# A change to a kernel

A Trainium2 kernel in raw Bass. Each change is traced through the code before it is run; then its result is given, and at the end why.

## The inputs

From the reference program:

~~~python
kernel_name = 'mk_cond_resid_d4_seqx_r4_f9c2e6'
~~~

The reference program's inputs, by name, type and shape:

~~~text
x: float32 [2, 1024, 256]
cond_64: float32 [2, 64]
fside_16xSxS_0: float32 [16, 1024, 1024]
mask_BxS_bf1: bool [2, 1024]
mask_BxS_bk0: bool [2, 1024]
L0_cond_wt: float32 [8, 256]
L0_cond_wg: float32 [8, 64]
L0_cond_w_gate: float32 [8, 256, 128]
L0_cond_w_up: float32 [8, 256, 128]
L0_cond_w_down: float32 [8, 128, 256]
L0_cond_sw_gate: float32 [256, 256]
L0_cond_sw_up: float32 [256, 256]
L0_cond_sw_down: float32 [256, 256]
L1_cond_g_norm: float32 [256]
L1_cond_Wq: float32 [256, 1024]
L1_cond_Wkv: float32 [256, 128]
L1_cond_q_scale: float32 [64]
L1_cond_k_scale: float32 [64]
L1_cond_null_attn_bias: float32 [16]
L1_cond_w0: float32 [1, 256]
L1_cond_b0: float32 [256]
L1_cond_g0: float32 [256]
L1_cond_w1: float32 [256, 256]
L1_cond_b1: float32 [256]
L1_cond_g1: float32 [256]
L1_cond_w2: float32 [256, 16]
L1_cond_b2: float32 [16]
L1_cond_Wout: float32 [1024, 256]
L1_cond_g_out: float32 [256]
L2_cond_g_in: float32 [256]
L2_cond_null_attn_bias: float32 [16]
L2_cond_Wq: float32 [256, 1024]
L2_cond_Wkv: float32 [256, 128]
L2_cond_Wo: float32 [1024, 256]
L2_cond_g_out: float32 [256]
L3_cond_g_norm: float32 [256]
L3_cond_Wq: float32 [256, 1024]
L3_cond_Wkv: float32 [256, 128]
L3_cond_q_scale: float32 [64]
L3_cond_k_scale: float32 [64]
L3_cond_null_attn_bias: float32 [16]
L3_cond_w0: float32 [1, 256]
L3_cond_b0: float32 [256]
L3_cond_g0: float32 [256]
L3_cond_w1: float32 [256, 256]
L3_cond_b1: float32 [256]
L3_cond_g1: float32 [256]
L3_cond_w2: float32 [256, 16]
L3_cond_b2: float32 [16]
L3_cond_Wout: float32 [1024, 256]
L3_cond_g_out: float32 [256]
~~~

## The kernel

This version passes the check below. Parts that the changes do not touch are left out, as marked.

~~~python
from contextlib import ExitStack, contextmanager
from itertools import count
import numpy as np
import concourse.bass as bass
from concourse import mybir
F32 = mybir.dt.float32
FR = mybir.dt.float32r
U8 = mybir.dt.uint8
U32 = mybir.dt.uint32
ALU = mybir.AluOpType
ACT = mybir.ActivationFunctionType
AX = mybir.AxisListType
P = 128
B, S, D = 2, 1024, 256
NT = S // P
NTT = B * NT
KD = D // P
H, DH = 16, 64
# ... lines 19 to 22 left out
BANK = 512
# ... lines 24 to 41 left out
    def __init__(self, eng, sem, start=0):
        self.eng, self.sem, self.start, self.n = eng, sem, start, 0
    def step(self, instruction):
        instruction.then_inc(self.sem, 1)
        self.n += 1
    def settle(self):
        self.eng.wait_ge(self.sem, self.start + self.n)
# ... lines 49 to 53 left out
def start(eng, sems, marks, *names):
    for name in names:
        eng.sem_inc(sems[name], marks[name])
# ... lines 57 to 60 left out
        def sb(name, shape, dt=F32):
            return stack.enter_context(nc.sbuf_tensor(f"{name}_{serial}", shape, dt))
# ... lines 63 to 67 left out
def f32(ap):
    return ap.bitcast(F32)
# ... lines 70 to 74 left out
def moe_route(nc, t, x, wt_t, cond_t, wg_t):
    names = ["x_in", "w_in", "x_tr", "x_hi", "x_lo", "w_hl", "logits", "dve", "exp_in", "exp_out"]
    with tensors(nc) as (sb, ps):
# ... lines 78 to 92 left out
        tr = [ps(f"route_tr{n}", [P, KD * P]) for n in range(2)]
        lp = ps("route_lp", [P, NTT, E])
        with Phase(nc, t, names) as (block, s):
# ... lines 96 to 108 left out
            def _(eng):
                eng.wait_ge(s["w_in"], 80)
                eng.wait_ge(s["x_in"], 64)
                for n in range(NTT):
                    if n >= 2:
                        eng.wait_ge(s["x_lo"], n - 1)
                    for k in range(KD):
                        last = eng.transpose(tr[n % 2][:, k * P:(k + 1) * P],
# ... lines 117 to 127 left out
            def _(eng):
                for n in range(NTT):
                    eng.wait_ge(s["x_tr"], n + 1)
                    eng.activation(t["xt_h"][:, :, n * P:(n + 1) * P],
                                   tr[n % 2][:].rearrange("p (k i) -> p k i", k=KD), ACT.Copy).then_inc(s["x_hi"], 1)
# ... lines 133 to 135 left out
            def _(eng):
# ... lines 137 to 141 left out
                own.step(eng.tensor_tensor(wt_l[:], wt[:], f32(wt_h[:]), ALU.subtract))
                eng.tensor_copy(cond_b[:], cond[:].unsqueeze(2).to_broadcast([G, B, P])).then_inc(s["w_hl"], 1)
                for n in range(NTT):
                    eng.wait_ge(s["x_hi"], n + 1)
                    eng.tensor_tensor(t["xt_l"][:, :, n * P:(n + 1) * P],
                                      tr[n % 2][:].rearrange("p (k i) -> p k i", k=KD),
                                      f32(t["xt_h"][:, :, n * P:(n + 1) * P]), ALU.subtract).then_inc(s["x_lo"], 1)
                eng.wait_ge(s["logits"], 1)
                own.step(eng.tensor_scalar(logits[:], lp[:], 0.5, None, ALU.mult))
# ... lines 151 to 156 left out
                eng.tensor_tensor(shifted[:], logits[:], top[:, :, 0:1].to_broadcast([P, NTT, E]),
                                  ALU.subtract).then_inc(s["exp_in"], 1)
# ... lines 159 to 161 left out
                iota = t["iota"][:].unsqueeze(1).to_broadcast([P, NTT, E])
                own.step(eng.tensor_tensor(chosen[:], iota, top_f[:, :, 0:1].to_broadcast([P, NTT, E]), ALU.is_equal))
                own.step(eng.tensor_tensor(other[:], iota, top_f[:, :, 1:2].to_broadcast([P, NTT, E]), ALU.is_equal))
                own.settle()
                own.step(eng.tensor_tensor(chosen[:], chosen[:], other[:], ALU.add))
                eng.wait_ge(s["exp_out"], 1)
                def normalize(eps):
                    own.step(eng.tensor_reduce(total[:], score[:], AX.X, ALU.add))
                    own.settle()
                    if eps:
                        own.step(eng.tensor_scalar(total[:], total[:], eps, None, ALU.add))
# ... lines 173 to 176 left out
                own.step(eng.tensor_tensor(score[:], score[:], inv[:].unsqueeze(2).to_broadcast([P, NTT, E]), ALU.mult))
                own.settle()
                own.step(eng.tensor_tensor(score[:], score[:], chosen[:], ALU.mult))
# ... lines 180 to 183 left out
                own.step(eng.tensor_tensor(t["expert_w"][:, 0:E, :].rearrange("p e n -> p n e"), score[:],
                                           inv[:].unsqueeze(2).to_broadcast([P, NTT, E]), ALU.mult))
                own.settle()
def moe_experts(nc, t, w_gate, w_up, w_down):
# ... lines 188 to 193 left out
    with tensors(nc) as (sb, ps):
# ... lines 195 to 209 left out
        with Phase(nc, t, names) as (block, s):
# ... lines 211 to 258 left out
            def _(eng):
                start(eng, s, marks, "slope", "hid_hi")
                with eng.Fori(0, NU // PAR) as it:
                    turn = Turns(s, it, marks)
                    def slope_of(c):
                        turn.wait(eng, "gu", c + 1)
                        turn.wait(eng, "hidden", c - 1)
                        eng.activation(slope[:, c % 2, :], gate[c % 2][:], ACT.Copy, scale=0.01).then_inc(s["slope"], 1)
                    slope_of(0)
                    for c in range(TURN):
# ... lines 269 to 272 left out
                        eng.activation(hid_h[:, c % 2, :], hid[:, c % 2, :], ACT.Copy).then_inc(s["hid_hi"], 1)
            @block.gpsimd
            def _(eng):
                start(eng, s, marks, "hid_lo")
                with eng.Fori(0, NU // PAR) as it:
                    turn = Turns(s, it, marks)
                    for c in range(TURN):
                        turn.wait(eng, "hid_hi", c + 1)
                        eng.tensor_tensor(hid_l[:, c % 2, :], hid[:, c % 2, :], f32(hid_h[:, c % 2, :]),
                                          ALU.subtract).then_inc(s["hid_lo"], 1)
            @block.vector
            def _(eng):
                start(eng, s, marks, "w_split", "hidden", "added")
                with eng.Fori(0, NU // PAR) as it:
                    turn = Turns(s, it, marks)
                    own = Own(eng, s["dve"], it * marks["dve"])
                    def split(q):
# ... lines 290 to 295 left out
                        eng.tensor_tensor(wl[:, q, :], raw[:, q, :], f32(wh[:, q, :]), ALU.subtract
                                          ).then_inc(s["w_split"], 1)
                    def add_down(c):
# ... lines 299 to 301 left out
                        for i in range(TPC):
                            n = (c % NC) * TPC + i
                            last = eng.scalar_tensor_tensor(t["x"][:, n, :], down[c % 2][:, i, :], unit_w[:, q, n:n + 1],
                                                            t["x"][:, n, :], ALU.mult, ALU.add)
                        last.then_inc(s["added"], 1)
                    split(0)
                    for c in range(TURN):
# ... lines 309 to 316 left out
                        eng.tensor_tensor(hid[:, c % 2, :], leaky[:, c % 2, :], up[c % 2][:], ALU.mult
# ... lines 318 to 321 left out
def relative_bias(nc, t, w):
    names = ["in", "dve", "act_in", "act_out", "tr", "tr_free", "tr_hi", "mm", "pool_in", "pool_out", "out"]
    NS = 2
    with tensors(nc) as (sb, ps):
# ... lines 326 to 338 left out
        tr = [ps(f"rb_tr{n}", [P, KD * P]) for n in range(2)]
        mm = ps("rb_mm", [P, NT, D])
        with Phase(nc, t, names) as (block, s):
# ... lines 342 to 357 left out
            def _(eng):
# ... lines 359 to 366 left out
                for full, hi, lo in ((w1, w1h, w1l), (w2, w2h, w2l)):
                    own.step(eng.tensor_tensor(lo[:], full[:], f32(hi[:]), ALU.subtract))
                for n in range(NT):
                    own.step(eng.scalar_tensor_tensor(h[:, n, :], vec["w0"][:], t["dist"][:, n:n + 1], vec["b0"][:],
                                                      ALU.mult, ALU.add))
                for layer in range(NS):
                    g = vec[f"g{layer}"]
                    if layer:
                        eng.wait_ge(s["mm"], 1)
                        own.step(eng.tensor_tensor(h[:], mm[:], vec["b1"][:].unsqueeze(1).to_broadcast([P, NT, D]),
                                                   ALU.add))
# ... lines 378 to 384 left out
                    eng.tensor_scalar(rstd[:], mv[:, :, 1], EPS, None, ALU.add).then_inc(s["act_in"], 1)
# ... lines 386 to 388 left out
                    for n in range(NT):
                        own.step(eng.tensor_scalar(h[:, n, :], h[:, n, :], mv[:, n, 0:1], rstd[:, n:n + 1],
                                                   ALU.subtract, ALU.mult))
                    own.settle()
                    eng.tensor_tensor(h[:], h[:], g[:].unsqueeze(1).to_broadcast([P, NT, D]), ALU.mult
                                      ).then_inc(s["act_in"], 1)
                    eng.wait_ge(s["act_out"], 2 * layer + 2)
                    own.step(eng.tensor_scalar(e[:], e[:], 1.0, None, ALU.add))
# ... lines 397 to 399 left out
                    eng.tensor_tensor(h[:], h[:], e[:], ALU.mult).then_inc(s["pool_out"], 1)
                    for n in range(NT):
                        eng.wait_ge(s["tr_hi"], NT * layer + n + 1)
                        eng.tensor_tensor(htl[:, :, n * P:(n + 1) * P], tr[n % 2][:].rearrange("p (k i) -> p k i", k=KD),
                                          f32(hth[:, :, n * P:(n + 1) * P]), ALU.subtract).then_inc(s["tr_free"], 1)
                eng.wait_ge(s["mm"], 2)
                eng.tensor_scalar(brow[:, 0:S], mm[0:H, 0:S // D, :].rearrange("p a b -> p (a b)"), b2[:], None, ALU.add
                                  ).then_inc(s["out"], 1)
            @block.scalar
            def _(eng):
                for layer in range(NS):
                    eng.wait_ge(s["act_in"], 2 * layer + 1)
                    eng.activation(rstd[:], rstd[:], ACT.Sqrt).then_inc(s["act_out"], 1)
                    eng.wait_ge(s["act_in"], 2 * layer + 2)
                    eng.activation(e[:], h[:], ACT.Exp, scale=-1.0).then_inc(s["act_out"], 1)
                    for n in range(NT):
                        if layer and n == 0:
                            eng.wait_ge(s["mm"], 1)
                        eng.wait_ge(s["tr"], NT * layer + n + 1)
                        eng.activation(hth[:, :, n * P:(n + 1) * P], tr[n % 2][:].rearrange("p (k i) -> p k i", k=KD),
                                       ACT.Copy).then_inc(s["tr_hi"], 1)
            @block.tensor
            def _(eng):
                for layer in range(NS):
                    eng.wait_ge(s["pool_out"], layer + 1)
                    for n in range(NT):
                        if NT * layer + n >= 2:
                            eng.wait_ge(s["tr_free"], NT * layer + n - 1)
                        for k in range(KD):
                            last = eng.transpose(tr[n % 2][:, k * P:(k + 1) * P], h[:, n, k * P:(k + 1) * P],
                                                 t["ident"][:])
                        last.then_inc(s["tr"], 1)
# ... lines 432 to 445 left out
def layer_weights(nc, t, w, cond, normed):
    names = ["in", "dve", "act", "fold", "null_mm", "pool"]
    with tensors(nc) as (sb, ps):
# ... lines 449 to 455 left out
        qs = sb("lw_qs", [P, DH])
        ss = sb("lw_ss", [P, 1])
        v0 = sb("lw_v0", [P, 1])
        v0m = sb("lw_v0m", [P, NPAIR * H])
        vps = ps("lw_vps", [H, D])
        n_in = 16 * (9 + 2 * normed)
        with Phase(nc, t, names) as (block, s):
            @block.sync
            def _(eng):
                def load(dst, src):
                    eng.dma_start(dst, src).then_inc(s["in"], 16)
                load(wq[:], w["Wq"].rearrange("(k p) n -> p k n", p=P))
                load(wx[:, :, 0:2 * DH], w["Wkv"].rearrange("(k p) n -> p k n", p=P))
                load(gain[:], w["g_norm"])
                load(k0[:], rows(cond[0, :]))
                for c in range(2):
                    load(v0[c * DH:(c + 1) * DH, :], cond[1, :].rearrange("(d o) -> d o", o=1))
                if normed:
                    load(t["kscale"][:], rows(w["k_scale"]))
                    load(qs[:], rows(w["q_scale"]))
                load(t["null_bias"][:], rows(w["null_attn_bias"]))
                load(t["gain_out"][:], rows(w["g_out"]))
                load(wo[:], w["Wout"].rearrange("(a p) n -> p a n", p=P))
                eng.wait_ge(s["in"], n_in)
            @block.vector
            def _(eng):
                own = Own(eng, s["dve"])
                own.step(eng.memset(v0m[:], 0.0))
                eng.wait_ge(s["in"], n_in)
                own.settle()
                for c in range(2):
                    last = eng.tensor_copy(v0m[c * DH:(c + 1) * DH, c:c + (H + 2) * (NPAIR - 1) + 1:H + 2],
                                           v0[c * DH:(c + 1) * DH, :].to_broadcast([DH, NPAIR]))
                last.then_inc(s["fold"], 1)
                for k in range(KD):
                    own.step(eng.tensor_scalar(wq[:, k, :], wq[:, k, :], gain[:, k:k + 1], None, ALU.mult))
                    own.step(eng.tensor_scalar(wx[:, k, 0:2 * DH], wx[:, k, 0:2 * DH], gain[:, k:k + 1], None, ALU.mult))
                if normed:
                    own.step(eng.scalar_tensor_tensor(t["kscale"][:], t["kscale"][:], 8.0, qs[:], ALU.mult, ALU.mult))
                    own.step(eng.tensor_tensor(k0n[:], k0[:], k0[:], ALU.mult))
                    own.settle()
                    own.step(eng.tensor_reduce(ss[:], k0n[:], AX.X, ALU.add))
                    own.settle()
                    eng.sem_inc(s["pool"], 1)
                    eng.wait_ge(s["act"], 1)
                    own.step(eng.tensor_scalar(ss[:], ss[:], 1e-12, None, ALU.max))
                    own.settle()
                    own.step(eng.reciprocal(ss[:], ss[:]))
                    own.settle()
                    own.step(eng.scalar_tensor_tensor(k0n[:], k0[:], ss[:, 0:1], t["kscale"][:], ALU.mult, ALU.mult))
                else:
                    own.step(eng.tensor_scalar(k0n[:], k0[:], DH ** -0.5, None, ALU.mult))
                own.settle()
                for k in range(KD):
                    own.step(eng.tensor_tensor(prod[:, k, :].rearrange("p (h d) -> p h d", h=H),
                                               wq[:, k, :].rearrange("p (h d) -> p h d", h=H),
                                               k0n[:].unsqueeze(1).to_broadcast([P, H, DH]), ALU.mult))
                own.settle()
                for k in range(KD):
                    own.step(eng.tensor_reduce(wx[:, k, 2 * DH:], prod[:, k, :].rearrange("p (h d) -> p h d", h=H),
                                               AX.X, ALU.add))
                own.settle()
                for full, hi in ((wq, "wq_h"), (wx, "wx_h"), (wo, "wo_h")):
                    own.step(eng.tensor_copy(t[hi][:], full[:]))
                own.settle()
                for full, hi, lo in ((wq, "wq_h", "wq_l"), (wx, "wx_h", "wx_l"), (wo, "wo_h", "wo_l")):
                    own.step(eng.tensor_tensor(t[lo][:], full[:], f32(t[hi][:]), ALU.subtract))
                eng.wait_ge(s["null_mm"], 1)
                own.step(eng.tensor_copy(t["null_out"][:], vps[:]))
                own.settle()
            @block.scalar
            def _(eng):
                if normed:
                    eng.wait_ge(s["pool"], 1)
                    eng.activation(ss[:], ss[:], ACT.Sqrt).then_inc(s["act"], 1)
            @block.tensor
            def _(eng):
                eng.wait_ge(s["in"], n_in)
                eng.wait_ge(s["fold"], 1)
                for a in range(NPAIR):
                    last = eng.matmul(vps[:], v0m[:, a * H:(a + 1) * H], wo[:, a, :], start=a == 0, stop=a == NPAIR - 1)
                last.then_inc(s["null_mm"], 1)
def project(nc, t, b, mask, normed):
    names = ["mask_in", "dve", "var", "std", "xn", "xtr", "xt_hi", "xt_lo", "q", "kv", "q_copy", "kv_copy", "sumsq",
# ... lines 540 to 545 stand in the diff
        xb = sb("pj_xb", [P, NT, D])
        stats = sb("pj_stats", [P, NT, 6])
# ... lines 548 to 554 stand in the diff
        ss = sb("pj_ss", [P, 2, H + 1])
        kn = sb("pj_kn", [P, DH])
        nul = sb("pj_nul", [P, H])
        qhl = sb("pj_qhl", [P, 2, H, 2 * DH], FR)
        khl = sb("pj_khl", [P, 2, 2 * P], FR)
        qt = sb("pj_qt", [P, 2, H, P], FR)
        xtr = ps("pj_xtr", [P, BANK])[:, 0:KD * P]
        qps = [ps(f"pj_q{n}", [P, H * DH]) for n in range(2)]
        kvp = ps("pj_kv", [P, BANK])
        trs = [ps(f"pj_tr{n}", [P, NG * P]) for n in range(2)]
        with Phase(nc, t, names) as (block, s):
            @block.sync
            def _(eng):
                eng.dma_start(mask8[:], mask[bass.ds(b, 1), :, :].rearrange("o p t -> p (o t)")
                              ).then_inc(s["mask_in"], 16)
                for n in range(NT):
                    eng.wait_ge(s["out"], GR * (n + 1))
                    eng.dma_start(t["q_dram"][:, :, n * P:(n + 1) * P].rearrange("h p i -> p h i"), f32(qt[:, n % 2, :, :])
                                  ).then_inc(s[f"store{n % 2}"], 16)
                eng.wait_ge(s["mask_in"], 16)
                eng.wait_ge(s["store0"], 16 * NT // 2)
                eng.wait_ge(s["store1"], 16 * NT // 2)
            @block.tensor
            def _(eng):
                def x_transpose(n):
                    eng.wait_ge(s["xn"], n + 1)
                    if n:
                        eng.wait_ge(s["xt_lo"], n)
                    for k in range(KD):
                        last = eng.transpose(xtr[:, k * P:(k + 1) * P], xb[:, n, k * P:(k + 1) * P], t["ident"][:])
                    last.then_inc(s["xtr"], 1)
# ... lines 586 to 592 stand in the diff
                            last = three_products(eng, qps[n % 2][:, c * BANK:(c + 1) * BANK], left[k],
                                                  [t[x][:, k, c * BANK:(c + 1) * BANK] for x in ("wq_h", "wq_l")],
                                                  k == 0, k == KD - 1)
                    last.then_inc(s["q"], 1)
                    if n:
                        eng.wait_ge(s["kv_copy"], n)
                    for k in range(KD):
                        last = three_products(eng, kvp[:, 0:2 * DH + H], left[k], [t[x][:, k, :] for x in ("wx_h", "wx_l")],
                                              k == 0, k == KD - 1)
                    last.then_inc(s["kv"], 1)
                def head_transposes(n):
                    for g in range(GR):
                        m = n * GR + g
                        if g == 0:
                            eng.wait_ge(s["k_ready"], n + 1)
                            blocks = [khl[:, n % 2, c * P:(c + 1) * P] for c in range(2)]
                        else:
                            eng.wait_ge(s["q_lo"], n + 1)
                            blocks = [qhl[:, n % 2, (g - 1) * NG + c, :] for c in range(NG)]
                        if m >= 2:
                            eng.wait_ge(s["out"], m - 1)
                        for c, block in enumerate(blocks):
# ... lines 615 to 627 stand in the diff
                if m:
                    eng.wait_ge(s["out"], m)
                if g == 0:
                    copy(t["k_hh"][:, n * P:(n + 1) * P], trs[m % 2][:, 0:P])
                    copy(t["k_lp"][:, n * P:(n + 1) * P], trs[m % 2][:, P:2 * P]).then_inc(s["out"], 1)
                else:
                    if n >= 2:
                        eng.wait_ge(s[f"store{n % 2}"], 16 * (n // 2))
                    copy(qt[:, n % 2, (g - 1) * NG:g * NG, :].rearrange("p h i -> p (h i)"), trs[m % 2][:]
                         ).then_inc(s["out"], 1)
            @block.vector
            def _(eng):
                own = Own(eng, s["dve"])
                for tile in (0, 1):
                    own.step(eng.memset(f32(khl[:, tile, P:2 * P]), 0.0))
                own.step(eng.tensor_copy(xb[:], t["x"][:, bass.ds(b * NT, NT), :]))
                eng.wait_ge(s["mask_in"], 16)
                own.step(eng.tensor_copy(pen[:], mask8[:]))
                own.settle()
                own.step(eng.tensor_scalar(pen[:], pen[:], BIG, -BIG, ALU.mult, ALU.add))
                for n in range(NT):
                    own.step(eng.bn_stats(stats[:, n, :], xb[:, n, :]))
                own.settle()
                for n in range(NT):
                    own.step(eng.bn_aggr(mv[:, n, :], stats[:, n, :]))
                own.settle()
                eng.tensor_scalar(rstd[:], mv[:, :, 1], EPS, None, ALU.add).then_inc(s["var"], 1)
                eng.wait_ge(s["std"], 1)
                own.step(eng.reciprocal(rstd[:], rstd[:]))
                own.settle()
                for n in range(NT):
                    eng.tensor_scalar(xb[:, n, :], xb[:, n, :], mv[:, n, 0:1], rstd[:, n:n + 1],
                                      ALU.subtract, ALU.mult).then_inc(s["xn"], 1)
                def x_low(n):
# ... lines 662 to 697 stand in the diff
                        eng.wait_ge(s["tr"], GR * (n - 2) + 1)
                    own.settle()
                    own.step(eng.tensor_copy(khl[:, c, 0:DH], kn[:]))
                    own.step(eng.tensor_copy(khl[:, c, DH:2 * DH], kn[:]))
                    own.step(eng.tensor_copy(khl[:, c, 3 * DH:3 * DH + 1], pen[:, n:n + 1]))
                    own.step(eng.scalar_tensor_tensor(t["neg_null"][:, n, :], nul[:], -1.0, t["null_bias"][:],
                                                      ALU.mult, ALU.subtract))
# ... lines 705 to 719 stand in the diff
                    return eng.activation(out, in_, ACT.Copy)
                eng.wait_ge(s["var"], 1)
                eng.activation(rstd[:], rstd[:], ACT.Sqrt).then_inc(s["std"], 1)
                def x_high(n):
# ... lines 724 to 759 stand in the diff
    GU = 8
    NGRP = U // GU
    TURNS = NPAIR // HP
    NBIAS = 4
    VSTEPS = 4
    SKEW = VSTEPS + 1
    toeplitz = bias is None
    n_bias = HP * 2 if toeplitz else U
    pieces, starts = [], []
    for u in range(U):
        n = (u // 2) % NT + 1
        starts.append(len(pieces))
        pieces += [(at, min(4, n - at)) for at in range(0, n, 4)]
    NPC = len(pieces)
    assert NPC % 2 == 0 and U % NBIAS == 0 and NGRP % 2 == 0
    def first(u):
        return u // U * NPC + starts[u % U]
    marks = dict(qk=U, biased=U, exp=U, tr=NPC, ev_a=NPC // 2, ev_d=NPC // 2, pv=NGRP, null_d=NGRP, null_e=NGRP,
                 inv_b=NGRP, bc=NGRP, bc_s=NGRP, out=NGRP, diag=U, nulls=HP, sums=3 * NGRP)
    names = list(marks) + ["q0", "q1", "ones", "gate"] + [f"bias{n}" for n in range(NBIAS)]
    NARROW = BANK - P
    def weights_at(g, j):
        full = 4 * (g % 2)
        return min(j, full) * BANK + max(0, j - full) * NARROW
    def unit(u):
        tile = (u // 2) % NT
        return u % U // (2 * NT), tile, u % 2, (tile + 1) * P
    def run(eng, step):
        def steps(it, at, to, has):
            for u in range(at, to):
                step(it, u, has)
        def peeled(it):
            return lambda n, per: 0 <= it * per + n < TURNS * per
        steps(-1, U - 2, U + SKEW, peeled(-1))
        with eng.Fori(0, TURNS - 1) as it:
            steps(it, SKEW, U + SKEW, lambda n, per: True)
        steps(TURNS - 1, SKEW, U + SKEW, peeled(TURNS - 1))
    with tensors(nc) as (sb, ps):
        q_hl = sb("at_q_hl", [P, HP, 2, S], FR)
        q_h1 = sb("at_q_h1", [P, HP, 2, S], FR)
        bt = sb("at_bias", [P, NBIAS, S])
        neg = sb("at_neg", [P, 2, S])
        prob = sb("at_prob", [P, 2, S])
        pt = [sb(f"at_pt{n}", [P, 2, 4 * n * BANK + 3 * NARROW + BANK]) for n in range(2)]
        nmax, rsum, nd, p0, inv = (sb(f"at_{n}", [P, 2, GU]) for n in ("nmax", "rsum", "nd", "p0", "inv"))
        inv_b = sb("at_inv_b", [P, GU, DH])
        bc_s = sb("at_bc_s", [P, BANK])
        nn = sb("at_nn", [P, NT, 2 * HP])
        s_ps = [ps(f"at_s{n}", [P, S]) for n in range(2)]
        t_ps = [ps(f"at_t{n}", [P, BANK]) for n in range(2)]
        o_ps = ps("at_o", [P, BANK])
        b_ps = ps("at_b", [P, BANK])
        def evacuate(eng, turn, u, n, copy, parity, name):
            m = first(u) + n
            if m >= first(u + 1) or m % 2 != parity:
                return
            turn.wait(eng, "tr", m + 1)
            turn.wait(eng, "pv", u // GU - 1)
            at, blocks = pieces[m % NPC]
            col = ((u // 2) % 4) * P
            g = u // GU % 2
            here = weights_at(g, at) + col
            one = pt[g][:, u % 2, here:here + P]
            pitch = BANK if at < 4 * g else NARROW
            copy(bass.AP(one.tensor, one.offset, [one.ap[0], [pitch, blocks], [1, P]]),
                 t_ps[parity][:, 0:blocks * P].rearrange("p (c i) -> p c i", i=P)).then_inc(s[name], 1)
        with Phase(nc, t, names) as (block, s):
            @block.sync
            def _(eng):
                if toeplitz:
                    eng.wait_ge(t["bands_sem"], t["bands_n"])
                with eng.Fori(0, TURNS) as it:
                    turn = Turns(s, it, marks)
                    def queries(p):
                        turn.wait(eng, "qk", (p + 1) * 2 * NT - U)
                        two = bass.ds(it * 2 * HP + 2 * p, 2)
                        eng.dma_start(f32(q_hl[:, p, :, :]), t["q_dram"][two, :, :].rearrange("h p i -> p h i")
                                      ).then_inc(s[f"q{p}"], 16)
                        eng.dma_start(f32(q_h1[0:DH, p, :, :]), t["q_dram"][two, 0:DH, :].rearrange("h p i -> p h i")
                                      ).then_inc(s[f"q{p}"], 16)
# ... lines 840 to 860 left out
            def _(eng):
# ... lines 862 to 875 left out
                def transposes(turn, u, n):
# ... lines 877 to 885 left out
                    last.then_inc(s["tr"], 1)
# ... lines 887 to 908 left out
                def step(it, u, has):
                    turn = Turns(s, it, marks)
                    if has(u + 2, U):
                        logits(it, u + 2)
                    if has(u, U):
                        transposes(turn, u, 0)
                        transposes(turn, u, 1)
                    g = u // GU - 1
                    if u % GU < VSTEPS and has(g, NGRP):
                        values(turn, g, u % GU)
                    if u % GU == 2 and has(g, NGRP):
                        broadcast(turn, g)
                start(eng, s, marks, "qk", "tr", "pv", "bc")
# ... lines 922 to 924 left out
            def _(eng):
# ... lines 926 to 930 left out
                def null_logits(turn, it, pair):
                    p = pair % HP
                    turn.wait(eng, "null_d", 2 * (pair - HP) + 2)
                    eng.sem_inc(s["gate"], 1)
# ... lines 935 to 937 left out
                def add_bias(turn, it, u):
# ... lines 939 to 946 left out
                    eng.sem_inc(s["gate"], 1)
                    eng.tensor_tensor_reduce(
                        out=neg[:, u % 2, 0:width], in0=s_ps[u % 2][:, 0:width], in1=bt[:, slot, lo:lo + width],
                        scale=-1.0, scalar=nn[:, tile, 2 * p + side:2 * p + side + 1], op0=ALU.add, op1=ALU.min,
# ... lines 951 to 955 left out
                def null_shift(turn, g):
# ... lines 957 to 959 left out
                    eng.tensor_tensor(per_tile(nd, g), per_tile(nmax, g), nn[:, tiles(g), 2 * p:2 * p + 2], ALU.subtract
                                      ).then_inc(s["null_d"], 1)
                def sums(turn, it, g):
# ... lines 963 to 965 left out
                    eng.tensor_tensor(inv[:, c, :], p0[:, c, :], rsum[:, c, :], ALU.add).then_inc(s["sums"], 1)
# ... lines 967 to 969 left out
                    eng.tensor_tensor(t["null_w"][:, tiles(g), bass.ds(it * 2 * HP + 2 * (g // 2), 2)],
                                      per_tile(p0, g), per_tile(inv, g), ALU.mult).then_inc(s["sums"], 1)
                    turn.wait(eng, "bc", g)
                    eng.tensor_copy(inv_b[:], inv[:, c, :].unsqueeze(2).to_broadcast([P, GU, DH])
                                    ).then_inc(s["inv_b"], 1)
                def output(turn, it, g):
# ... lines 976 to 978 left out
                    eng.tensor_tensor(t["o_t"][:, bass.ds(it * HP + g // 2, 1), at:at + BANK
                                               ].rearrange("p o i -> p (o i)"),
                                      o_ps[:], bc_s[:], ALU.mult).then_inc(s["out"], 1)
                def step(it, u, has):
                    turn = Turns(s, it, marks)
                    if has(u + 2, U):
                        if (u + 2) % (2 * NT) == 0:
                            null_logits(turn, it, (u + 2) // (2 * NT))
                        add_bias(turn, it, u + 2)
                    if has(u, U):
                        evacuate(eng, turn, u, 0, eng.tensor_copy, 1, "ev_d")
                        evacuate(eng, turn, u, 1, eng.tensor_copy, 1, "ev_d")
                        if u % GU == GU - 1:
                            null_shift(turn, u // GU)
                    g = u // GU - 1
                    if u % GU == 0 and has(g, NGRP):
                        sums(turn, it, g)
                    if u % GU == VSTEPS and has(g, NGRP):
                        output(turn, it, g)
# ... lines 998 to 1000 left out
            def _(eng):
                def copy(out, in_):
                    return eng.activation(out, in_, ACT.Copy)
                def exponent(turn, u):
# ... lines 1005 to 1007 left out
                    turn.wait(eng, "tr", first(u - 1))
# ... lines 1009 to 1015 left out
                def copy_broadcast(turn, g):
                    turn.wait(eng, "bc", g + 1)
                    turn.wait(eng, "out", g)
                    copy(bc_s[:], b_ps[:]).then_inc(s["bc_s"], 1)
                def step(it, u, has):
                    turn = Turns(s, it, marks)
                    if has(u + 1, U):
                        exponent(turn, u + 1)
                    g = u // GU - 1
                    if u % GU == VSTEPS and has(g, NGRP):
                        copy_broadcast(turn, g)
                    if has(u, U):
                        evacuate(eng, turn, u, 0, copy, 0, "ev_a")
                        evacuate(eng, turn, u, 1, copy, 0, "ev_a")
                        if u % GU == GU - 1:
                            null_exponent(turn, u // GU)
                start(eng, s, marks, "exp", "ev_a", "null_e", "bc_s")
                run(eng, step)
            if not toeplitz:
                @block.gpsimd
                def _(eng):
                    start(eng, s, marks, "diag")
                    with eng.Fori(0, TURNS) as it:
                        for u in range(U):
# ... lines 1040 to 1042 left out
                            eng.sem_inc(s["gate"], 1)
# ... lines 1044 to 1046 left out
def close_layer(nc, t, b, out):
    names = ["o_hi", "o_lo", "n_tr", "n_copy", "y", "y_copy", "var", "std", "dve", "scaled", "added", "stored"]
    with tensors(nc) as (sb, ps):
# ... lines 1050 to 1057 left out
        with Phase(nc, t, names) as (block, s):
            @block.scalar
            def _(eng):
                for n in range(NT):
                    if n >= 2:
                        eng.wait_ge(s["y"], n - 1)
                    eng.activation(oh[:, n % 2, :, :], t["o_t"][:, :, n * P:(n + 1) * P], ACT.Copy).then_inc(s["o_hi"], 1)
                    eng.wait_ge(s["n_tr"], n + 1)
                    eng.activation(nwt[:, n % 2, :], nps[n % 2][:, 0:P], ACT.Copy).then_inc(s["n_copy"], 1)
                    if n:
                        eng.wait_ge(s["y"], n)
                        eng.activation(y[:, n - 1, :], yps[(n - 1) % 2][:, 0:D], ACT.Copy).then_inc(s["y_copy"], 1)
                eng.wait_ge(s["y"], NT)
                eng.activation(y[:, NT - 1, :], yps[(NT - 1) % 2][:, 0:D], ACT.Copy).then_inc(s["y_copy"], 1)
                eng.wait_ge(s["var"], 1)
                eng.activation(rstd[:], rstd[:], ACT.Sqrt).then_inc(s["std"], 1)
# ... lines 1074 to 1089 left out
            def _(eng):
                own = Own(eng, s["dve"])
                for n in range(NT):
                    eng.wait_ge(s["o_hi"], n + 1)
                    eng.tensor_tensor(ol[:, n % 2, :, :], t["o_t"][:, :, n * P:(n + 1) * P], f32(oh[:, n % 2, :, :]),
                                      ALU.subtract).then_inc(s["o_lo"], 1)
# ... lines 1096 to 1104 left out
                eng.tensor_scalar(rstd[:], mv[:, :, 1], EPS, None, ALU.add).then_inc(s["var"], 1)
# ... lines 1106 to 1108 left out
                for n in range(NT):
                    own.step(eng.tensor_scalar(y[:, n, :], y[:, n, :], mv[:, n, 0:1], rstd[:, n:n + 1],
                                               ALU.subtract, ALU.mult))
                own.settle()
                own.step(eng.tensor_tensor(y[:], y[:], t["gain_out"][:].unsqueeze(1).to_broadcast([P, NT, D]), ALU.mult))
                own.settle()
                x = t["x"][:, bass.ds(b * NT, NT), :]
                if out is None:
                    own.step(eng.tensor_tensor(x, x, y[:], ALU.add))
                    own.settle()
                else:
                    eng.tensor_tensor(y[:], x, y[:], ALU.add).then_inc(s["added"], 1)
# ... lines 1121 to 1127 left out
def program(nc, a, out):
    q_dram = nc.dram_tensor("q_dram", [H, P, S], F32, kind="Internal").ap()
    brow = nc.dram_tensor("brow_dram", [H, BROW], F32, kind="Internal").ap()
    with ExitStack() as stack, tensors(nc) as (sb, _):
# ... lines 1132 to 1147 left out
        for layer, normed in ((1, True), (2, False), (3, True)):
            w = {n: a[f"L{layer}_{n}"] for n in WEIGHTS[layer]}
            if not normed:
                w = {{"g_in": "g_norm", "Wo": "Wout"}.get(n, n): ap for n, ap in w.items()}
            if normed:
                t["bands_n"] += 16
                relative_bias(nc, t, w)
            with tensors(nc) as (sbl, _):
# ... lines 1156 to 1169 left out
                layer_weights(nc, t, w, a["cond"], normed)
                with nc.Fori(0, B) as b:
                    project(nc, t, b, a["mask_f"] if normed else a["mask_k"], normed)
                    attend(nc, t, None if normed else a["fside"])
# ... lines 1174 to 1208 left out
~~~

## The check

Each version is built for the chip and then run in the instruction-level simulator with its race detector on. The run must end, and the outputs must be finite and agree with the reference within bounds. A version can fail by a data race, a semaphore race, a deadlock, NaN or inf, wrong values, a read of memory that it has not written, or a refusal by the build. The simulator fills memory that was never written with NaN and refuses most reads of bytes that still belong to an earlier tile.

## Change 1, to the kernel above

~~~diff
--- before.py
+++ after.py
@@ -540,6 +540,9 @@
              "norm", "q_ready", "q_hi", "q_lo", "k_ready", "tr", "out", "store0", "store1"]
     NG = 4
     GR = 1 + H // NG
+    BY_DVE, BY_ACT = (0, 3), (1, 2, 4)
+    LAG = 2
+    NQ = 3
     with tensors(nc) as (sb, ps):
         mask8 = sb("pj_mask8", [P, NT], U8)
         pen = sb("pj_pen", [P, NT])
@@ -548,7 +551,7 @@
         mv = sb("pj_mv", [P, NT, 2])
         rstd = sb("pj_rstd", [P, NT])
         xth, xtl = (sb(f"pj_xt{n}", [P, KD, S], FR) for n in "hl")
-        qs = sb("pj_qs", [P, 2, H * DH])
+        qs = sb("pj_qs", [P, NQ, H * DH])
         sq = sb("pj_sq", [P, 2, H * DH])
         kvs = sb("pj_kvs", [P, 2, 2 * DH + H])
         ksq = sb("pj_ksq", [P, DH])
@@ -586,7 +589,7 @@
                 def projections(n):
                     eng.wait_ge(s["xt_lo"], n + 1)
                     if n >= 2:
-                        eng.wait_ge(s["q_lo"], n - 1)
+                        eng.wait_ge(s["q_copy"], n - 1)
                     left = [[x[:, k, n * P:(n + 1) * P] for x in (xth, xtl)] for k in range(KD)]
                     for c in range(H * DH // BANK):
                         for k in range(KD):
@@ -615,13 +618,15 @@
                             last = eng.transpose(trs[m % 2][:, c * P:(c + 1) * P].bitcast(FR), block, t["ident_r"][:])
                         last.then_inc(s["tr"], 1)
                 x_transpose(0)
-                for n in range(NT):
-                    projections(n)
+                for n in range(NT + LAG):
+                    if n < NT:
+                        projections(n)
                     if n + 1 < NT:
                         x_transpose(n + 1)
-                    if n:
-                        head_transposes(n - 1)
-                head_transposes(NT - 1)
+                    if n >= LAG:
+                        head_transposes(n - LAG)
+            def heads(n):
+                return qs[:, n % NQ, :].rearrange("p (h d) -> p h d", h=H)
             def evacuate(eng, n, g, copy):
                 m = n * GR + g
                 eng.wait_ge(s["tr"], m + 1)
@@ -662,36 +667,33 @@
                     eng.wait_ge(s["xt_hi"], n + 1)
                     eng.tensor_tensor(xtl[:, :, n * P:(n + 1) * P], xtr.rearrange("p (k i) -> p k i", k=KD),
                                       f32(xth[:, :, n * P:(n + 1) * P]), ALU.subtract).then_inc(s["xt_lo"], 1)
-                x_low(0)
-                for n in range(NT):
-                    if n + 1 < NT:
-                        x_low(n + 1)
+                def sum_squares(n):
+                    eng.wait_ge(s["kv_copy"], n + 1)
+                    eng.wait_ge(s["q_copy"], n + 1)
+                    if n:
+                        eng.wait_ge(s["sumsq"], n)
+                    own.step(eng.tensor_tensor(ksq[:], kvs[:, n % 2, 0:DH], kvs[:, n % 2, 0:DH], ALU.mult))
+                    own.step(eng.tensor_reduce(ss[:, n % 2, 0:H], sq[:, n % 2, :].rearrange("p (h d) -> p h d", h=H),
+                                               AX.X, ALU.add))
+                    own.settle()
+                    eng.tensor_reduce(ss[:, n % 2, H:H + 1], ksq[:], AX.X, ALU.add).then_inc(s["sumsq"], 1)
+                def keys(n):
                     c = n % 2
-                    eng.wait_ge(s["kv_copy"], n + 1)
                     if n:
                         eng.wait_ge(s["k_ready"], n)
-                    heads = sq[:, c, :].rearrange("p (h d) -> p h d", h=H)
                     if normed:
-                        own.step(eng.tensor_tensor(ksq[:], kvs[:, c, 0:DH], kvs[:, c, 0:DH], ALU.mult))
-                        own.settle()
-                        own.step(eng.tensor_reduce(ss[:, c, H:H + 1], ksq[:], AX.X, ALU.add))
-                        eng.wait_ge(s["q_copy"], n + 1)
-                        own.step(eng.tensor_reduce(ss[:, c, 0:H], heads, AX.X, ALU.add))
-                        own.settle()
-                        eng.sem_inc(s["sumsq"], 1)
                         eng.wait_ge(s["norm"], n + 1)
                         own.step(eng.tensor_scalar(ss[:, c, :], ss[:, c, :], 1e-12, None, ALU.max))
                         own.settle()
                         own.step(eng.reciprocal(ss[:, c, :], ss[:, c, :]))
                         own.settle()
+                        eng.tensor_tensor(heads(n), heads(n), ss[:, c, 0:H].unsqueeze(2).to_broadcast([P, H, DH]), ALU.mult
+                                          ).then_inc(s["q_ready"], 1)
                         own.step(eng.scalar_tensor_tensor(kn[:], kvs[:, c, 0:DH], ss[:, c, H:H + 1], t["kscale"][:],
                                                           ALU.mult, ALU.mult))
                         own.step(eng.tensor_tensor(nul[:], kvs[:, c, 2 * DH:], ss[:, c, 0:H], ALU.mult))
-                        eng.tensor_tensor(qs[:, c, :].rearrange("p (h d) -> p h d", h=H),
-                                          qs[:, c, :].rearrange("p (h d) -> p h d", h=H),
-                                          ss[:, c, 0:H].unsqueeze(2).to_broadcast([P, H, DH]), ALU.mult
-                                          ).then_inc(s["q_ready"], 1)
                     else:
+                        eng.wait_ge(s["kv_copy"], n + 1)
                         own.step(eng.tensor_scalar(kn[:], kvs[:, c, 0:DH], DH ** -0.5, None, ALU.mult))
                         own.step(eng.tensor_copy(nul[:], kvs[:, c, 2 * DH:]))
                     if n >= 2:
@@ -705,15 +707,23 @@
                     own.settle()
                     eng.tensor_tensor(khl[:, c, 2 * DH:3 * DH], kn[:], f32(khl[:, c, 0:DH]), ALU.subtract
                                       ).then_inc(s["k_ready"], 1)
+                def q_low(n):
                     eng.wait_ge(s["q_hi"], n + 1)
-                    source = (qs[:, c, :] if normed else qps[c][:]).rearrange("p (h d) -> p h d", h=H)
-                    eng.tensor_tensor(qhl[:, c, :, DH:], source, f32(qhl[:, c, :, 0:DH]), ALU.subtract
+                    eng.tensor_tensor(qhl[:, n % 2, :, DH:], heads(n), f32(qhl[:, n % 2, :, 0:DH]), ALU.subtract
                                       ).then_inc(s["q_lo"], 1)
-                    if n:
-                        for g in range(0, GR, 2):
-                            evacuate(eng, n - 1, g, eng.tensor_copy)
-                for g in range(0, GR, 2):
-                    evacuate(eng, NT - 1, g, eng.tensor_copy)
+                x_low(0)
+                for n in range(NT + LAG + 1):
+                    if n + 1 < NT:
+                        x_low(n + 1)
+                    if LAG <= n < NT + LAG:
+                        q_low(n - LAG)
+                    if n > LAG:
+                        for g in BY_DVE:
+                            evacuate(eng, n - LAG - 1, g, eng.tensor_copy)
+                    if 1 <= n <= NT:
+                        keys(n - 1)
+                    if normed and n < NT:
+                        sum_squares(n)
             @block.scalar
             def _(eng):
                 def copy(out, in_):
@@ -724,36 +734,44 @@
                     eng.wait_ge(s["xtr"], n + 1)
                     eng.activation(xth[:, :, n * P:(n + 1) * P], xtr.rearrange("p (k i) -> p k i", k=KD), ACT.Copy
                                    ).then_inc(s["xt_hi"], 1)
+                def copies(n):
+                    c = n % 2
+                    eng.wait_ge(s["q"], n + 1)
+                    if n >= NQ:
+                        eng.wait_ge(s["q_lo"], n - NQ + 1)
+                    q_copied = eng.activation(qs[:, n % NQ, :], qps[c][:], ACT.Copy)
+                    if normed:
+                        if n >= 2:
+                            eng.wait_ge(s["sumsq"], n - 1)
+                        q_copied = eng.activation(sq[:, c, :], qps[c][:], ACT.Square)
+                    q_copied.then_inc(s["q_copy"], 1)
+                    eng.wait_ge(s["kv"], n + 1)
+                    if n >= 2:
+                        eng.wait_ge(s["k_ready"], n - 1)
+                    eng.activation(t["v"][:, n, :], kvp[:, DH:2 * DH], ACT.Copy)
+                    eng.activation(kvs[:, c, :], kvp[:, 0:2 * DH + H], ACT.Copy).then_inc(s["kv_copy"], 1)
+                def norms(n):
+                    eng.wait_ge(s["sumsq"], n + 1)
+                    eng.activation(ss[:, n % 2, :], ss[:, n % 2, :], ACT.Sqrt).then_inc(s["norm"], 1)
+                def q_high(n):
+                    if normed:
+                        eng.wait_ge(s["q_ready"], n + 1)
+                    if n >= 2:
+                        eng.wait_ge(s["tr"], GR * (n - 1))
+                    eng.activation(qhl[:, n % 2, :, 0:DH], heads(n), ACT.Copy).then_inc(s["q_hi"], 1)
                 x_high(0)
-                for n in range(NT):
-                    c = n % 2
+                for n in range(NT + LAG + 1):
                     if n + 1 < NT:
                         x_high(n + 1)
-                    if n >= 2:
-                        eng.wait_ge(s["q_lo"], n - 1)
-                        eng.wait_ge(s["k_ready"], n - 1)
-                    if normed:
-                        eng.wait_ge(s["q"], n + 1)
-                        eng.activation(qs[:, c, :], qps[c][:], ACT.Copy)
-                        eng.activation(sq[:, c, :], qps[c][:], ACT.Square).then_inc(s["q_copy"], 1)
-                    eng.wait_ge(s["kv"], n + 1)
-                    eng.activation(t["v"][:, n, :], kvp[:, DH:2 * DH], ACT.Copy)
-                    eng.activation(kvs[:, c, :], kvp[:, 0:2 * DH + H], ACT.Copy).then_inc(s["kv_copy"], 1)
-                    if normed:
-                        eng.wait_ge(s["sumsq"], n + 1)
-                        eng.activation(ss[:, c, :], ss[:, c, :], ACT.Sqrt).then_inc(s["norm"], 1)
-                        eng.wait_ge(s["q_ready"], n + 1)
-                    else:
-                        eng.wait_ge(s["q"], n + 1)
-                    if n >= 2:
-                        eng.wait_ge(s["tr"], GR * (n - 1))
-                    source = (qs[:, c, :] if normed else qps[c][:]).rearrange("p (h d) -> p h d", h=H)
-                    eng.activation(qhl[:, c, :, 0:DH], source, ACT.Copy).then_inc(s["q_hi"], 1)
-                    if n:
-                        for g in range(1, GR, 2):
-                            evacuate(eng, n - 1, g, copy)
-                for g in range(1, GR, 2):
-                    evacuate(eng, NT - 1, g, copy)
+                    if normed and 1 <= n <= NT:
+                        norms(n - 1)
+                    if LAG <= n < NT + LAG:
+                        q_high(n - LAG)
+                    if n > LAG:
+                        for g in BY_ACT:
+                            evacuate(eng, n - LAG - 1, g, copy)
+                    if n < NT:
+                        copies(n)
 def attend(nc, t, bias):
     HP = 2
     U = HP * NT * 2
~~~

### Trace

1. Hunks in order.
 - Names: constants `BY_DVE = (0, 3)`, `BY_ACT = (1, 2, 4)`, `LAG = 2`, `NQ = 3`.
 - Tiles: `qs` goes from 2 to 3 slots, 8 to 12 KiB per partition.
 - `projections`: the wait that frees `qps[n % 2]` becomes `q_copy >= n - 1`.
 - Tensor loop: runs to `NT + LAG`, with `head_transposes(n - LAG)`; helper `heads(n)` views `qs[:, n % NQ]`.
 - Vector: body split into `sum_squares`, `keys` and `q_low`; the loop runs to `NT + LAG + 1`, evacuating tile `n - LAG - 1`.
 - Scalar: split into `copies`, `norms` and `q_high`; the same evacuation index with `BY_ACT`.

2. Constants: NT = 8, GR = 1 + 16/4 = 5, KD = 2. `BY_DVE` and `BY_ACT` together cover g = 0..4 once each. `qps[n]` is [P, 1024] fp32, two banks; each `trs` is one bank.

3. `qs` space: 4 KiB per partition is added. The total cannot be formed, since other live tiles are in left-out lines; no finding rests on it.

4. Is `qps[n % 2]` free when `projections(n)` writes it? Its readers are now `copies(n - 2)`: the Copy to `qs` and, if normed, the Square to `sq`, whose completion raises `q_copy`. ScalarE is strict FIFO. `q_low` reads `heads(n)`, no longer `qps`. For n = 2 the wait is `q_copy >= 1`, from tile 0. The non-normed path increments on the Copy itself. The new wait covers every reader.

5. Is a `qs` slot free at `copies(n)`? Slot n % 3 was last used by tile n - 3; `eng.wait_ge(s["q_lo"], n - NQ + 1)` at n = 3 asks 1, meaning `q_low(0)` is done, and that follows `q_hi` of tile 0. This holds.

6. `sq`, `ss`, `kvs`. `copies(2)` waits `sumsq >= 1`, raised by a reduce placed after `own.settle()`, so the read of `sq` slot 0 is complete. `kvs` slot 0 is refilled after `k_ready >= 1`, past both reads of it: `sum_squares(0)` and `keys(0)`. `ksq` is rewritten after `sumsq >= n`. In `sum_squares`, `own.settle()` lies between the write of `ksq` and its reduce. `norms(n)` waits `sumsq >= n + 1`, and `keys(n)` waits `norm >= n + 1`. Every value is written before its first read.

7. Order of `out`. `evacuate` waits `tr >= m + 1` and, for m > 0, `out >= m`. With m = 5n + g, the increments come one by one: g = 0 vector, g = 1 and 2 scalar, g = 3 vector, g = 4 scalar. Two engines raise `out`, but each waits for the exact previous count. On the tensor side `head_transposes` waits `out >= m - 1` for m >= 2, meaning evacuation m - 2 has emptied `trs[m % 2]`. No two accesses to one bank overlap.

8. Do the three loops agree on position? First tensor trips:
 - before the loop: `x_transpose(0)`
 - n = 0: `projections(0)`, `x_transpose(1)`
 - n = 1: `projections(1)`, `x_transpose(2)`
 - n = 2: `projections(2)`, `x_transpose(3)`, `head_transposes(0)`
 - n = 3: `projections(3)`, `x_transpose(4)`, `head_transposes(1)`

9. Vector trips (normed, layer 1 first):
 - n = 0: `x_low(1)`, `sum_squares(0)`
 - n = 1: `x_low(2)`, `keys(0)`, `sum_squares(1)`
 - n = 2: `x_low(3)`, `q_low(0)`, `keys(1)`, `sum_squares(2)`
 - n = 3: `x_low(4)`, `q_low(1)`, evacuations of tile 0, g = 0 and 3.
 
 Scalar trips:
 - n = 0: `x_high(1)`, `copies(0)`
 - n = 1: `x_high(2)`, `norms(0)`, `copies(1)`
 - n = 2: `x_high(3)`, `norms(1)`, `q_high(0)`, `copies(2)`
 - n = 3: `x_high(4)`, `norms(2)`, `q_high(1)`, evacuations of tile 0, g = 1, 2 and 4.

10. Do trips 0 to 2 make progress? `projections(1)` needs `kv_copy >= 1`, from scalar trip 0. `projections(2)` needs `q_copy >= 1` and `kv_copy >= 2`, from scalar trips 0 and 1. `norms(0)` needs `sumsq >= 1` from vector trip 0, `keys(0)` needs `norm >= 1`, and `q_high(0)` needs `q_ready >= 1` from `keys(0)`. `x_transpose(3)` precedes the head transposes, so `x_high(3)` and `x_low(3)` proceed. `q_low(0)` then raises `q_lo` to 1, and `k_ready` is already 1.

11. `head_transposes(0)` on the tensor queue. m = 0: `k_ready >= 1` met, `tr` becomes 1. m = 1: `q_lo >= 1` met, `tr` becomes 2. m = 2: `if m >= 2: eng.wait_ge(s["out"], m - 1)` asks `out >= 1`. Who raises `out` to 1? Only evacuation m = 0, which is g = 0 and in `BY_DVE`, so it runs in vector trip 3.

12. Can vector trip 3 reach it? The trip begins with `x_low(4)`, whose wait is `eng.wait_ge(s["xt_hi"], n + 1)`, value 5. The fifth `xt_hi` comes from `x_high(4)`, first in scalar trip 3, which waits `xtr >= 5`. The fifth `xtr` is from `x_transpose(4)`, in tensor trip 3, after `head_transposes(0)` on the same queue. The tensor queue is stopped at m = 2 inside that call.

13. The ring is: tensor waits for `out` 1; vector would give it but waits for `xt_hi` 5; scalar would give that but waits for `xtr` 5; tensor would give that only after `out` 1. Could another increment open it? `out` is raised only in `evacuate`, `xtr` only in `x_transpose`, `xt_hi` only in `x_high`. TensorE pulling weight loads ahead does not help, since matmuls stay in program order and the wait stands before the transposes. The counts at the stop are `out` 0, `xtr` 4, `xt_hi` 4, `tr` 2.

14. Was the ring absent before? The old tensor trip n ended with `head_transposes(n - 1)`, and the old vector trip n evacuated tile n - 1, after `x_low(n + 1)`, whose transpose came earlier in tensor trip n. The new tensor trip n transposes tile n - 2, but evacuation of that tile is in trip n + 1, behind `x_low(n + 2)`. The lag differs by one, while two `trs` banks hold only two of five groups.

15. Remaining places. `q_high` waits `tr >= GR * (n - 1)` before reusing `qhl`, and `khl` keeps its `tr >= GR * (n - 2) + 1`; both cover earlier reads. Non-normed `q_high` reads `qs` written on the same engine a few instructions earlier with no wait. That belongs to layer 2, after the stop. Operands of the new instructions are SBUF or PSUM on Scalar and SBUF on Vector, and legal.

16. Weighing: the wait ring is met in layer 1, the first batch, on every schedule, because it depends only on program order and counts. No race was found before that point, and the unseen space total is the only way to another first failure. The forecast is a deadlock in `project`, with the tensor queue at `out >= 1`.

Verdict before the run: it deadlocks (chance of passing: 2 in 100).

### Result

The version deadlocked.

~~~text
DeadlockException: Deadlock detected!
simulate(): machine quiescent with 20 timeline(s) still parked — deadlock:
  core 0 I-1469: parked on SemWait { wait: SyncWait { sync_type: semaphore, id: 120, ant_name: Some("phase19"), wait_mode: sem_ge_imm, wait_value: Some(5), wait_reg: None }, receive_overhead_ns: 0 }
  core 0 I-1574: parked on SemWait { wait: SyncWait { sync_type: semaphore, id: 120, ant_name: Some("phase19"), wait_mode: sem_ge_imm, wait_value: Some(1), wait_reg: None }, receive_overhead_ns: 29 }
  core 0 I-2016: parked on SemWait { wait: SyncWait { sync_type: semaphore, id: 107, ant_name: Some("phase6"), wait_mode: sem_ge_imm, wait_value: Some(5), wait_reg: None }, receive_overhead_ns: 7 }
[cut]
~~~

## Trying a fix

Step 13 found this ring: `phase19` is `out`, awaited at 1 by tensor and 5 by sync's store; `phase6` is `xt_hi`, awaited at 5 by vector. The message is cut before scalar's `xtr`. Step 15's non-normed `qs` read lacks a wait too, that is, one of its own; the patch mends the ring and adds such a wait.

~~~diff
--- before.py
+++ after.py
@@ -713,12 +713,11 @@
                                       ).then_inc(s["q_lo"], 1)
                 x_low(0)
-                for n in range(NT + LAG + 1):
+                for n in range(NT + LAG):
                     if n + 1 < NT:
                         x_low(n + 1)
-                    if LAG <= n < NT + LAG:
+                    if n >= LAG:
                         q_low(n - LAG)
-                    if n > LAG:
                         for g in BY_DVE:
-                            evacuate(eng, n - LAG - 1, g, eng.tensor_copy)
+                            evacuate(eng, n - LAG, g, eng.tensor_copy)
                     if 1 <= n <= NT:
                         keys(n - 1)
@@ -757,18 +756,19 @@
                     if normed:
                         eng.wait_ge(s["q_ready"], n + 1)
+                    else:
+                        eng.wait_ge(s["q_copy"], n + 1)
                     if n >= 2:
                         eng.wait_ge(s["tr"], GR * (n - 1))
                     eng.activation(qhl[:, n % 2, :, 0:DH], heads(n), ACT.Copy).then_inc(s["q_hi"], 1)
                 x_high(0)
-                for n in range(NT + LAG + 1):
+                for n in range(NT + LAG):
                     if n + 1 < NT:
                         x_high(n + 1)
                     if normed and 1 <= n <= NT:
                         norms(n - 1)
-                    if LAG <= n < NT + LAG:
+                    if n >= LAG:
                         q_high(n - LAG)
-                    if n > LAG:
                         for g in BY_ACT:
-                            evacuate(eng, n - LAG - 1, g, copy)
+                            evacuate(eng, n - LAG, g, copy)
                     if n < NT:
                         copies(n)
~~~

Trip n now evacuates tile n - LAG, the tile tensor transposes in that trip. Its remaining waits point to earlier trips or earlier places: `x_high`, `x_low`, `q_high`, `q_low`, transposes, evacuations, then `keys` and `sum_squares`. The new `q_copy` wait names a count raised two trips before, so it cannot block. Reaching simulation shows that the larger `qs` fits. The main risk is a race hidden behind the deadlock, in `ss` or layer 2; none was found in the printed lines. Chance of passing: 88 in 100.

The patched version passed the check.

The run confirms that the ring is gone, but not the `q_copy` wait, which no run tested alone; the patched version was not run on a chip. The cause's "lacks a wait too" is too broad: for tiles 0 to 6 the `kv` wait already orders the read. The patch gives up the extra trip before evacuation but keeps `LAG` and `NQ`.

## Why change 1 failed

A wait is safe in a chain of in-order queues only if the increment that it needs is not queued behind the waiting call itself. The rule comes from the code's queue order and counts. Before the change, each tile's evacuation followed no `x_transpose` later than the one that preceded its head transposes.

These are real semaphore waits, which the Trainium skill's page on debugging hangs names as a cause when unsatisfiable, so a chip would hang too (not run).

The trace in hindsight. Steps 11 to 13 decided it, finding the ring with `out` 0, `xtr` 4, `xt_hi` 4 and `tr` 2.

Step 15 needs refining in "with no wait". For tiles 0 to 6, `copies(n + 1)` waits for `kv` n + 2, and the tensor queue gives that only after `kv_copy` n + 1, which ScalarE's FIFO places after the `qs` copy. "A few instructions earlier" is seven other activations for tile 0. Moving the evacuations keeps this link, and for tile 7 Vector evacuates tile 6 after `q_low(6)` and ScalarE waits for that `out` before `q_high(7)`; in the patched version the `q_copy` wait is redundant.

The space doubt of step 3 rested on left-out lines; the failing version reached simulation, so it was built.

To carry over. When work moves between the trips of a software pipeline over in-order queues, check for each trip that the consumer that frees a buffer is not queued behind a wait that the producer satisfies, directly or through other queues, only after its blocked call.
